# A change to a kernel

A Trainium2 kernel in raw Bass. Each change is traced through the code before it is run; then its result is given, and at the end why.

## The inputs

From the reference program:

~~~python
kernel_name = 'mk_recurrent_d1_jaxref_r8_604d7a'
~~~

The reference program's inputs, by name, type and shape:

~~~text
L0_attn_x: float32 [4, 1024, 128]
L0_attn_ln1_w: float32 [6, 128]
L0_attn_ln1_b: float32 [6, 128]
L0_attn_wq: float32 [6, 128, 128]
L0_attn_wk: float32 [6, 128, 128]
L0_attn_wv: float32 [6, 128, 128]
L0_attn_wo: float32 [6, 128, 128]
L0_attn_bo: float32 [6, 128]
L0_attn_ln2_w: float32 [6, 128]
L0_attn_ln2_b: float32 [6, 128]
L0_attn_w1: float32 [6, 128, 512]
L0_attn_w2: float32 [6, 512, 128]
L0_ffn_router_w: float32 [8, 128]
L0_ffn_router_b: float32 [8]
L0_ffn_expert_w: float32 [8, 128, 128]
L0_ffn_expert_b: float32 [8, 128]
~~~

## The kernel

This version passes the check below. Parts that the changes do not touch are left out, as marked.

~~~python
from contextlib import ExitStack
import concourse.bass as bass
from concourse import mybir
ALU = mybir.AluOpType
ACT = mybir.ActivationFunctionType
AX_X = mybir.AxisListType.X
F32 = mybir.dt.float32
F32R = mybir.dt.float32r
I32 = mybir.dt.int32
U32 = mybir.dt.uint32
BF16 = mybir.dt.bfloat16
EPS = 1e-5
SLOPE = 0.01
def build_program(nc, x_in, ln_params, wq, wk, wv, wo, bo, w1, w2, router_wT, router_b, expert_wT, expert_b, out):
    NBATCH, T, D = x_in.shape
    L = wq.shape[0]
    FF = w1.shape[2]
    E = router_wT.shape[1]
    H = 8
    DH = D // H
    P = 128
    NT = T // P
    HALF = T // 2
    NC = FF // P
    NF = 2 * NC
    assert NBATCH == 4 and D == P and NT == 8 and NC == 4 and E == 8
    with ExitStack() as ctx:
# ... lines 28 to 33 left out
        psT = ps("psT", [P, T])
        psM = ps("psM", [P, T])
        psY = ps("psY", [P, HALF])
        psS = ps("psS", [P, HALF])
        psH = ps("psH", [P, 2, HALF])
        xraw = sb("xraw", [P, NBATCH, T])
        X = sb("X", [P, NBATCH, T])
        gate = sb("gate", [P, NBATCH, T])
        wq_all = sb("wq_all", [P, L, D])
        wk_all = sb("wk_all", [P, L, D])
        wv_all = sb("wv_all", [P, L, D])
        wo_all = sb("wo_all", [P, L, D])
        w1_all = sb("w1_all", [P, L, FF])
        w2_all = sb("w2_all", [P, L, NC, D])
        lnp = sb("lnp", [P, 4, L])
        bo_row = sb("bo_row", [1, L, D])
# ... lines 50 to 67 left out
        xh1 = sb("xh1", [P, 2, T])
        xnT = sb("xnT", [P, T])
# ... lines 70 to 72 left out
        expk = sb("expk", [P, T])
        expkT = sb("expkT", [P, T])
        qmax = sb("qmax", [P, NT * H])
        qsum = sb("qsum", [P, NT * H])
        qrec = sb("qrec", [P, NT * H])
        qe = sb("qe", [P, T])
        qsm = sb("qsm", [P, T])
        qsmT = sb("qsmT", [P, T])
        gT = sb("gT", [P, D])
        ctxT = sb("ctxT", [P, D])
        mix = sb("mix", [P, D])
        bias = sb("bias", [P, L, D])
        xh2 = sb("xh2", [P, T])
        xn2 = sb("xn2", [P, T])
        xn2_hi = sb("xn2_hi", [P, 2, T], F32R)
        xn2_lo = sb("xn2_lo", [P, 2, T], F32R)
        hsl = sb("hsl", [P, 2, HALF])
        hid = sb("hid", [P, NC, HALF])
        Q = 32
        NQ = P // Q
        blocks1 = sb("blocks1", [P, T])
        turned1 = sb("turned1", [P, T])
        turn2 = sb("turn2", [P, 2, T])
# ... lines 96 to 101 stand in the diff
        SLOTS = TT + E
        GROUP = 4
        NGROUP = SLOTS // GROUP
        lg = sb("lg", [P, TT, E])
        lmax = sb("lmax", [P, TT])
        eq = sb("eq", [P, TT, E])
        lmax2 = sb("lmax2", [P, TT])
        le = sb("le", [P, TT, E])
        lsum = sb("lsum", [P, TT])
        top_weight = sb("top_weight", [P, TT])
        onehot = sb("onehot", [P, TT, E], BF16)
        earlier = sb("earlier", [P, P], BF16)
        earlier_f = sb("earlier_f", [P, P])
        every = sb("every", [P, P], BF16)
        ones256 = sb("ones256", [P, TT * E])
        tile_row = sb("tile_row", [P, SLOTS], I32)
        tile_row_f = sb("tile_row_f", [P, SLOTS])
        in_tile = sb("in_tile", [P, E, TT])
        running = sb("running", [P, E, TT])
        count = sb("count", [P, E])
        count_neg = sb("count_neg", [P, E], I32)
        pad_int = sb("pad_int", [P, E], I32)
        pad = sb("pad", [P, E])
# ... lines 125 to 133 left out
        expert_all = turn2[:, :, :].rearrange("p a (e c) -> p (a e) c", c=2 * D)
        zeros = blocks1
        xs_xsT = sb("xs_xsT", [P, 2, GROUP * P])
        xs = xs_xsT[:, 0, :].rearrange("p (g d) -> p g d", d=D)
        xsT = xs_xsT[:, 1, :]
        wb = sb("wb", [P, GROUP, 2 * D])
        ys = sb("ys", [P, GROUP, D])
        bvm = sb("bvm", [P, D])
        sorted_x = nc.dram_tensor("sorted_x", [SLOTS * P, D], F32).ap()
        sorted_y = nc.dram_tensor("sorted_y", [SLOTS * P, D], F32).ap()
        expert_rows = nc.dram_tensor("expert_rows", [E, P, 2 * D], F32).ap()
        WARM_UP = 64
        def expert_tokens(b):
            return (xs_xsT if b % 2 == 0 else wb)[:, :, :].rearrange("p a c -> p (a c)")
        FIRST = 11
        def group_of(s):
            return s - FIRST if 0 <= s - FIRST < NGROUP else None
        S = {}
        def sig(name):
            if name not in S:
                S[name] = sem(name)
            return S[name]
        def wait(eng, name, value):
            if isinstance(value, int) and value <= 0:
# ... lines 158 to 164 stand in the diff
        def pool_subtracts_maxima(n):
            return DIFF_FIRST <= n < DIFF_END
        def by_pool(n):
            return max(0, min(n, STATS_END) - STATS_FIRST)
        def by_vector2(n):
            return n - by_pool(n)
        def by_vector1(n):
            return turned_before1(n) - by_pool(n)
        def turned_before1(n):
# ... lines 174 to 179 stand in the diff
            return n < 2
        def bank_pair(a):
            return a[:, :, :].rearrange("p a t -> p (a t)")
        def attention_bank(n):
            return bank_pair(psH) if in_front(n) else psT[:, :]
        def there(n):
            return 0 <= n < ITEMS
        def parts(n):
            return xn2_hi[:, n % 2, :], xn2_lo[:, n % 2, :]
        def tile(a, t):
            return a[:, t * P:(t + 1) * P]
        def by_head(a):
            return a.rearrange("p (g d) -> p g d", d=DH)
        def over_head(a):
            return a.unsqueeze(2).broadcast_to([P, NT * H, DH])
        def xb(a, b, lo=0, n=T):
            return a[:, b, lo:lo + n]
        def param(k, n):
            return lnp[:, k, n // NBATCH:n // NBATCH + 1]
        def by_block(a):
            return a.rearrange("p (t i d) -> p i t d", i=NQ, d=Q)
        def by_tile(a):
            return a.rearrange("p (j t x) -> p t j x", j=NQ, x=Q)
        def natural(a):
            return a.rearrange("p (t j x) -> p t j x", j=NQ, x=Q)
        block = ctx.enter_context(nc.Block())
        @block.sync
        def _(sp):
            def zero_rows():
                sp.wait_ge(sig("zeros_ready"), 1)
                rows = sorted_x.rearrange("(p r) d -> p (r d)", p=P)
                for k in range(SLOTS // NT):
                    sp.dma_start(rows[:, k * T:(k + 1) * T], zeros[:, :]).then_inc(sig("rows_zeroed"), 16)
            def gather_expert_rows():
                sp.wait_ge(sig("expert_loaded"), 32)
                sp.dma_start(expert_rows.rearrange("e p c -> p e c"), expert_all[:, :, :]) \
                    .then_inc(sig("sorted_rows_out"), 16)
            def rows_of(a, g):
                return a.rearrange("(g s p) d -> p g s d", s=GROUP, p=P)[:, g, :, :]
            def load_group(g):
                sp.dma_start(xs[:, :, :], rows_of(sorted_x, g)).then_inc(sig("sorted_loaded"), 16)
                for k in range(GROUP):
                    e = sp.value_load(tile_expert[0:1, g * GROUP + k:g * GROUP + k + 1], min_val=0, max_val=E - 1)
                    sp.dma_start(wb[:, k, :], expert_rows[bass.ds(e, 1), :, :].rearrange("a p c -> p (a c)")) \
                        .then_inc(sig("sorted_loaded"), 16)
            def groups(s):
                g = group_of(s)
                if g is not None:
                    sp.wait_ge(sig("ys_ready"), g + 1)
                    sp.dma_start(rows_of(sorted_y, g), ys[:, :, :]).then_inc(sig("sorted_rows_out"), 16)
                g = group_of(s + 1)
                if g is not None:
                    if g == 0:
                        sp.wait_ge(sig("sorted_rows_out"), 16)
                        sp.wait_ge(sig("scattered"), 16 * TT)
                        sp.wait_ge(sig("tile_expert_ready"), 1)
                    load_group(g)
            def quadrants(dst, through, name):
# ... lines 238 to 261 stand in the diff
                    sp.dma_start(out[b].rearrange("(p t) d -> p (t d)", p=P), xraw[:, b, :]) \
                        .then_inc(sig("stored"), 16)
                for half in range(2):
                    sp.wait_ge(sig("last_out_ready"), half + 1)
                    cols = slice(half * HALF, (half + 1) * HALF)
                    sp.dma_start(out[NBATCH - 1].rearrange("(p t) d -> p (t d)", p=P)[:, cols],
                                 xraw[:, NBATCH - 1, cols]).then_inc(sig("stored"), 16)
                sp.wait_ge(sig("stored"), 16 * (NBATCH + 1))
            sp.dma_start(xraw[:, 0, :], x_in[0].rearrange("(p t) d -> p (t d)", p=P)) \
                .then_inc(sig("x_first_loaded"), 16)
            sp.dma_start(w1_all[:, 0, :], w1[0]).then_inc(sig("ffn_first_loaded"), 16)
            sp.dma_start(wk_all[:, 0, :], wk[0]).then_inc(sig("first_loaded"), 16)
            sp.dma_start(wq_all[:, 0, :], wq[0]).then_inc(sig("first_loaded"), 16)
            for b in range(1, NBATCH):
                sp.dma_start(xraw[:, b, :], x_in[b].rearrange("(p t) d -> p (t d)", p=P)) \
                    .then_inc(sig(f"x_loaded_{b}"), 16)
                if b == 1:
                    sp.dma_start(wv_all[:, 0, :], wv[0]).then_inc(sig("first_loaded"), 16)
                    sp.dma_start(wo_all[:, 0, :], wo[0]).then_inc(sig("first_loaded"), 16)
            sp.dma_start(w2_all[:, 0, :, :], w2[0].rearrange("(p c) d -> p c d", c=NC)) \
                .then_inc(sig("ffn_first_loaded"), 16)
            for dst, src in ((wk_all, wk), (wq_all, wq), (wv_all, wv), (wo_all, wo)):
                sp.dma_start(dst[:, 1:L, :], src[1:L].rearrange("l p d -> p l d")).then_inc(sig("attn_loaded"), 16)
            sp.dma_start(expert_all[:, :, 0:D], expert_wT).then_inc(sig("expert_loaded"), 16)
            sp.dma_start(expert_all[:, :, D:2 * D],
                         expert_b.rearrange("(a e) d -> a e d", a=1).broadcast_to([P, E, D])) \
                .then_inc(sig("expert_loaded"), 16)
# ... lines 289 to 317 stand in the diff
            def transposes(dst, src):
                for t in range(NT):
                    last = nc.tensor.transpose(tile(dst, t), tile(src, t), ident[:, :])
                return last
            def split_product(dst, hi_w, lo_w, hi_x, lo_x):
                nc.tensor.matmul(dst, hi_w, hi_x, start=True, stop=False)
                nc.tensor.matmul(dst, lo_w, hi_x, start=False, stop=False)
                return nc.tensor.matmul(dst, hi_w, lo_x, start=False, stop=True)
            def first_items_by_feature(b):
                pe.wait_ge(sig("xh1_ready"), xh1_parts(b))
                pe.wait_ge(sig("xh1_half_ready"), b + 1)
                wait(pe, "xnT_ready", b)
                wait(pe, "x1_added", b - 1)
                transposes(bank_pair(psH), xh1[:, b % 2, :]).then_inc(sig("t1_done"), 1)
            def normalised_tiles(b, half):
                pe.wait_ge(sig("x0_ready"), 2 * b + half + 1)
                if half == 0:
                    wait(pe, "lg_ready", b)
                else:
                    pe.wait_ge(sig("xn0T_ready"), 2 * b + 1)
                for t in range(4):
                    last = nc.tensor.transpose(tile(psY, t), xb(gate, b, (4 * half + t) * P, P), ident[:, :])
                last.then_inc(sig("t0_done"), 1)
            def logits(b):
                pe.wait_ge(sig("router_loaded"), 32)
                pe.wait_ge(sig("xn0T_ready"), 2 * b + 2)
                for t in range(NT):
                    last = nc.tensor.matmul(psY[:, t * E:(t + 1) * E], tile(expert_tokens(b), t), rwT[:, :],
                                            start=True, stop=True)
                last.then_inc(sig("logits_done"), 1)
# ... lines 348 to 356 left out
            def turn_rows(g):
                pe.wait_ge(sig("sorted_loaded"), 16 * (GROUP + 1) * (g + 1))
                pe.wait_ge(sig("mix_ready"), FIRST + g - 1)
                for k in range(GROUP):
                    last = nc.tensor.transpose(psS[:, k * P:(k + 1) * P], xs[:, k, :], ident[:, :])
                last.then_inc(sig("xs_turned"), 1)
            def apply_expert(g):
                pe.wait_ge(sig("xsT_ready"), g + 1)
                for k in range(GROUP):
                    last = nc.tensor.matmul(psS[:, k * P:(k + 1) * P], tile(xsT, k), wb[:, k, 0:D], start=True, stop=True)
                last.then_inc(sig("ys_done"), 1)
# ... lines 368 to 371 left out
            def value_bias(l):
# ... lines 373 to 377 left out
                wait(pe, "mix_ready", l)
                nc.tensor.matmul(psS[:, 0:1], wv_all[:, l, :], lnp[:, 1, l:l + 1], start=True, stop=True) \
                    .then_inc(sig("bv_done"), 1)
            def output_bias(l):
                pe.wait_ge(sig("bv_ready"), l + 1)
                nc.tensor.matmul(psS[:, 0:D], bvm[:, :], wo_all[:, l, :], start=True, stop=False)
                nc.tensor.matmul(psS[:, 0:D], eighths[0:1, :], bo_row[:, l, :], start=False, stop=True) \
                    .then_inc(sig("bias_done"), 1)
            def hidden(n, *chunks):
                if not there(n):
                    return
                for i in chunks:
# ... lines 390 to 397 left out
                    wait(pe, "hid_ready", NF * n + i - 1)
# ... lines 399 to 402 left out
            def output(n, *chunks):
                if not there(n):
                    return
                for i in chunks:
# ... lines 407 to 410 left out
                    if c == 0:
                        wait(pe, "y_added", 2 * n + i // NC)
                    for t in range(4):
                        last = nc.tensor.matmul(tile(psY, t), tile(hid[:, c, :], t), w2_all[:, n // NBATCH, c, :],
                                                start=(c == 0 and t == 0), stop=(c == NC - 1), skip_group_check=True)
                    last.then_inc(sig("y_done"), 1)
            def keys(n):
                if there(n):
                    pe.wait_ge(sig("xnT_ready"), n + 1)
                    if n > 0 and in_front(n - 1):
                        pe.wait_ge(sig("expkT_ready"), n)
                    else:
                        wait(pe, "x1_added", n)
                    for h in (0, 1):
                        last = nc.tensor.matmul(psT[:, h * HALF:(h + 1) * HALF], wk_all[:, n // NBATCH, :],
                                                xnT[:, h * HALF:(h + 1) * HALF], start=True, stop=True)
                    last.then_inc(sig("k_done"), 1)
            def queries(n):
                if there(n):
                    pe.wait_ge(sig("xnT_ready"), n + 1)
                    wait(pe, "q_turned", n)
                    if n == 3:
                        pe.wait_ge(sig("place_step"), 2)
                    for h in (0, 1):
                        last = nc.tensor.matmul(psM[:, h * HALF:(h + 1) * HALF], wq_all[:, n // NBATCH, :],
                                                xnT[:, h * HALF:(h + 1) * HALF], start=True, stop=True)
                    last.then_inc(sig("q_done"), 1)
# ... lines 438 to 454 stand in the diff
                if there(n):
                    pe.wait_ge(sig("gT_ready"), n + 1)
                    nc.tensor.matmul(psS[:, 0:D], wv_all[:, n // NBATCH, :], gT[:, :], start=True, stop=True) \
                        .then_inc(sig("ctx_done"), 1)
            def mixing(n):
                if there(n):
                    pe.wait_ge(sig("ctx_ready"), n + 1)
                    nc.tensor.matmul(psS[:, 0:D], ctxT[:, :], wo_all[:, n // NBATCH, :], start=True, stop=True) \
                        .then_inc(sig("mix_done"), 1)
            def attention(n):
# ... lines 465 to 472 stand in the diff
                    last.then_inc(sig("attn_done"), 1)
            def norm2_by_feature(n):
                if n == 0:
                    pe.wait_ge(sig("xh2_ready"), 4)
                    pe.wait_ge(sig("q_turned"), 3)
                else:
                    pe.wait_ge(sig("xh2_ready"), 4 * n + 2)
                    pe.wait_ge(sig("last_xh2_ready"), 1)
                    pe.wait_ge(sig("q_turned"), n + 1)
                transposes(psM, xh2).then_inc(sig("t2_done"), 1)
            warm_up()
            value_bias(0)
            first_items_by_feature(0)
            normalised_tiles(0, 0)
            output_bias(0)
            keys(0)
            queries(0)
            normalised_tiles(0, 1)
            first_items_by_feature(1)
            keys_by_token(0)
            logits(0)
            key_sums(0)
# ... lines 495 to 775 left out
        def _(act):
            def feature_major(b, half):
                act.wait_ge(sig("t0_done"), 2 * b + half + 1)
                wait(act, "logits_done", b - 1)
# ... lines 780 to 784 left out
            def rows_by_feature(g):
                act.wait_ge(sig("xs_turned"), g + 1)
                nc.scalar.activation(xsT[:, :], psS[:, :], ACT.Copy).then_inc(sig("xsT_ready"), 1)
# ... lines 788 to 790 left out
            def slope(n, *chunks):
                if there(n):
                    for i in chunks:
                        act.wait_ge(sig("h_done"), NF * n + i + 1)
                        wait(act, "hid_ready", NF * n + i - 1)
                        nc.scalar.activation(hsl[:, i % 2, :], psH[:, i % 2, :], ACT.Copy, scale=SLOPE) \
                            .then_inc(sig("hsl_ready"), 1)
            def norm1(n, part):
                if there(n):
                    wait(act, "g_done", n - 1)
                    if n < NBATCH:
                        act.wait_ge(sig("both_shift_ready"), n + 1)
                    else:
                        act.wait_ge(sig("ln1_shift"), turned_before1(n) + 1)
                        if n - 2 >= NBATCH:
                            act.wait_ge(sig("blocks1_ready"), turned_before1(n - 2) + 1)
                    for t in (2 * part, 2 * part + 1):
                        if n < NBATCH:
                            src, to, by = xraw, both_shift[:, n, t:t + 1], both_rstd[:, n, t:t + 1]
                        else:
                            src, to, by = X, shift[:, 0, t:t + 1], rstd[:, 0, t:t + 1]
                        last = nc.scalar.activation(tile(xh1[:, n % 2, :], t), xb(src, n % NBATCH, t * P, P),
                                                    ACT.Identity, bias=to, scale=by)
                    last.then_inc(sig("xh1_ready"), 1)
            def norm2(n, part):
                if there(n):
# ... lines 817 to 819 left out
                    wait(act, "blocks2_ready", turned_before2(n))
                    for t in (2 * part, 2 * part + 1):
                        last = nc.scalar.activation(tile(xh2, t), xb(X, n % NBATCH, t * P, P), ACT.Identity,
                                                    bias=shift[:, 1, t:t + 1], scale=rstd[:, 1, t:t + 1])
                    last.then_inc(sig("xh2_ready"), 1)
            def attention_input(n):
                if there(n):
                    wait(act, "k_done", n)
                    wait(act, "q_done", n)
                    if n < NBATCH:
                        act.wait_ge(sig("t1_done"), n + 1)
                        act.wait_ge(sig("param_loaded"), 16 * 2)
                        nc.scalar.activation(xnT[:, :], bank_pair(psH), ACT.Identity, bias=param(1, n),
                                             scale=param(0, n)).then_inc(sig("xnT_ready"), 1)
                    else:
                        act.wait_ge(sig("turned1_ready"), 16 * NQ * (turned_before1(n) + 1))
                        nc.scalar.activation(natural(xnT[:, :]), by_tile(turned1[:, :]), ACT.Identity,
                                             bias=param(1, n), scale=param(0, n)).then_inc(sig("xnT_ready"), 1)
            def hidden_input(n):
                if not there(n):
                    return
                wait(act, "xn2_lo_ready", 2 * n)
                if n == 0 or n == ITEMS - 1:
                    act.wait_ge(sig("t2_done"), 1 if n == 0 else 2)
                    nc.scalar.activation(xn2[:, :], psM[:, :], ACT.Identity, bias=param(3, n), scale=param(2, n)) \
                        .then_inc(sig("xn2_ready"), 1)
                else:
                    act.wait_ge(sig("turned2_ready"), 16 * NQ * (turned_before2(n) + 1))
                    nc.scalar.activation(natural(xn2[:, :]), by_tile(turned2), ACT.Identity, bias=param(3, n),
                                         scale=param(2, n)).then_inc(sig("xn2_ready"), 1)
                act.wait_ge(sig("xn2_ready"), n + 1)
                wait(act, "h_done", NF * (n - 1))
                nc.scalar.activation(parts(n)[0], xn2[:, :], ACT.Copy).then_inc(sig("xn2_hi_ready"), 1)
# ... lines 853 to 864 stand in the diff
                if there(n):
                    act.wait_ge(sig("qe_ready"), n + 1)
                    nc.scalar.activation(qe[:, :], qe[:, :], ACT.Exp).then_inc(sig("expq_ready"), 1)
            act.dma_start(rwT[:, :], router_wT).then_inc(sig("router_loaded"), 16)
            act.dma_start(lnp[:, :, :], ln_params).then_inc(sig("param_loaded"), 16)
            act.dma_start(bo_row[:, :, :], bo.rearrange("l (a d) -> a l d", a=1)).then_inc(sig("param_loaded"), 16)
            norm1(0, 0)
            norm1(0, 1)
            attention_input(0)
            act.dma_start(rb_bc[:, :], router_b.rearrange("(a e) -> a e", a=1).broadcast_to([P, E])) \
                .then_inc(sig("router_loaded"), 16)
            norm1(1, 0)
            norm1(1, 1)
            feature_major(0, 0)
            exp_keys(0)
            feature_major(0, 1)
            attention_input(1)
            keys_by_token(0)
            exp_queries(0)
            feature_major(1, 0)
            exp_keys(1)
            norm1(2, 0)
            feature_major(1, 1)
# ... lines 888 to 1042 left out
            def slot(s):
# ... lines 1044 to 1054 left out
                if s != ITEMS + 1:
                    norm2(s - 2, 2)
                exp_keys(s - 1)
                if s != ITEMS + 1:
# ... lines 1059 to 1115 left out
        def _(dve):
            def tile_statistics(norm, name, src, tiles=range(NT)):
                for t in tiles:
                    last = nc.vector.bn_stats(st[:, norm, t, :], src(t))
                last.then_inc(sig(name + "_st"), 1)
            def token_statistics(norm, name, st_count, count):
# ... lines 1122 to 1129 left out
                nc.vector.tensor_scalar(sdev[:, norm, :], sdev[:, norm, :], 1.0 / D, EPS, ALU.mult, ALU.add) \
# ... lines 1131 to 1134 left out
            def input_statistics(b):
# ... lines 1136 to 1140 left out
                for t in range(NT):
                    last = nc.vector.bn_stats(st[:, k, t, :], xb(xraw, b, t * P, P))
                last.then_inc(sig("in_st"), 1)
# ... lines 1144 to 1151 left out
                nc.vector.tensor_scalar(sdev[:, k, :], sdev[:, k, :], 1.0 / D, None, ALU.mult) \
# ... lines 1153 to 1159 left out
            def first_norm1_half(b):
                dve.wait_ge(sig("both_shift_ready"), b + 1)
                wait(dve, "g_done", b - 1)
                for t in range(NT // 2, NT):
                    last = nc.vector.tensor_scalar(tile(xh1[:, b % 2, :], t), xb(xraw, b, t * P, P),
                                                   both_rstd[:, b, t:t + 1], both_shift[:, b, t:t + 1],
                                                   ALU.mult, ALU.add)
                last.then_inc(sig("xh1_half_ready"), 1)
            def last_norm2_half():
                n = ITEMS - 1
                dve.wait_ge(sig("ln2_shift"), n + 1)
                dve.wait_ge(sig("blocks2_ready"), turned_before2(n))
                for t in range(NT // 2, NT):
                    last = nc.vector.tensor_scalar(tile(xh2, t), xb(X, n % NBATCH, t * P, P), rstd[:, 1, t:t + 1],
                                                   shift[:, 1, t:t + 1], ALU.mult, ALU.add)
                last.then_inc(sig("last_xh2_ready"), 1)
# ... lines 1176 to 1276 left out
            def expert_bias(g):
                dve.wait_ge(sig("ys_done"), g + 1)
                dve.wait_ge(sig("sorted_rows_out"), 16 * (g + 1))
                nc.vector.tensor_tensor(ys[:, :, :], psS[:, :].rearrange("p (k d) -> p k d", d=D), wb[:, :, D:2 * D],
# ... lines 1281 to 1283 left out
            def stage_w1(l):
                wait(dve, "h_done", NF * 4 * l)
# ... lines 1286 to 1291 left out
            def add_y(n, half):
                if there(n) and n < ITEMS - 1:
# ... lines 1294 to 1301 left out
            def gate_last():
# ... lines 1303 to 1305 left out
                dve.wait_ge(sig("xh2_ready"), 4 * (ITEMS - 1) + 2)
                nc.vector.tensor_tensor(X[:, b, :], gate[:, b, :], X[:, b, :], ALU.mult).then_inc(sig("gated"), 1)
            def last_output(half):
# ... lines 1309 to 1311 left out
                dve.wait_ge(sig("y_done"), NF * (ITEMS - 1) + NC * (half + 1))
                nc.vector.tensor_tensor(gate[:, b, cols], gate[:, b, cols], psY[:, :], ALU.mult) \
                    .then_inc(sig("y_added"), 1)
                dve.wait_ge(sig("y_added"), 2 * (ITEMS - 1) + half + 1)
                dve.wait_ge(sig("input_gated"), 1)
                nc.vector.tensor_tensor(xraw[:, b, cols], xraw[:, b, cols], gate[:, b, cols], ALU.add) \
                    .then_inc(sig("last_out_ready"), 1)
            def leaky(n, *chunks):
                if there(n):
                    for i in chunks:
                        dve.wait_ge(sig("hsl_ready"), NF * n + i + 1)
                        wait(dve, "y_done", NF * n + i - 3)
                        nc.vector.tensor_tensor(hid[:, i % NC, :], psH[:, i % 2, :], hsl[:, i % 2, :], ALU.max) \
                            .then_inc(sig("hid_ready"), 1)
            def add_attention(n):
                if there(n):
                    dve.wait_ge(sig("attn_done"), n + 1)
                    if n < NBATCH:
                        dve.wait_ge(sig("x0_ready"), 2 * n + 2)
# ... lines 1331 to 1333 left out
            def statistics2(n):
                if there(n):
                    dve.wait_ge(sig("x1_added"), n + 1)
                    wait(dve, "ln2_shift", n)
# ... lines 1338 to 1340 left out
            def statistics1(n, half):
                if there(n) and n >= NBATCH:
                    wait(dve, "y_added", 2 * (n - NBATCH) + half + 1)
                    wait(dve, "ln1_shift", turned_before1(n))
                    norm1_half(n % NBATCH, half)
            def variances1(n):
                if there(n) and n >= NBATCH:
                    k = turned_before1(n)
                    wait(dve, "ln1_shift", k)
                    if not pool_makes_statistics(n):
                        token_statistics(0, "ln1", 2 * k + 2, by_vector1(n) + 1)
            def blocks_of_norm1(n):
                if there(n) and n >= NBATCH:
                    k = turned_before1(n)
                    dve.wait_ge(sig("xh1_ready"), xh1_parts(n))
                    wait(dve, "through1_ready", 16 * k)
                    if k == 0:
                        dve.wait_ge(sig("rows_zeroed"), 16 * (SLOTS // NT))
                    nc.vector.transpose(blocks1[:, :], by_block(xh1[:, n % 2, :])).then_inc(sig("blocks1_ready"), 1)
            def blocks_of_norm2(n):
                if there(n) and 0 < n < ITEMS - 1:
                    k = turned_before2(n)
                    dve.wait_ge(sig("xh2_ready"), 4 * (n + 1))
                    wait(dve, "through2_ready", 16 * k)
# ... lines 1365 to 1370 stand in the diff
                    nc.vector.tensor_reduce(negkmax[:, n % 2:n % 2 + 1], psT[:, :], AX_X, ALU.max, negate=True) \
                        .then_inc(sig("negkmax_ready"), 1)
            def query_blocks(n):
                if there(n):
                    dve.wait_ge(sig("q_done"), n + 1)
                    wait(dve, "qsm_ready", n)
                    nc.vector.transpose(qe[:, :], psM[:, :]).then_inc(sig("q_turned"), 1)
            def query_maxima(n):
                if there(n):
                    dve.wait_ge(sig("q_turned"), n + 1)
                    wait(dve, "qe_ready", n)
                    nc.vector.tensor_reduce(qmax[:, :], by_head(qe[:, :]), AX_X, ALU.max) \
                        .then_inc(sig("qmax_ready"), 1)
            def query_differences(n):
                if there(n) and not pool_subtracts_maxima(n):
                    dve.wait_ge(sig("qmax_ready"), n + 1)
                    nc.vector.tensor_tensor(by_head(qe[:, :]), by_head(qe[:, :]), over_head(qmax[:, :]),
                                            ALU.subtract).then_inc(sig("qe_ready"), 1)
            def queries_by_feature(n):
                if there(n):
                    dve.wait_ge(sig("qsm_ready"), n + 1)
                    wait(dve, "attn_done", n)
                    nc.vector.transpose(qsmT[:, :], qsm[:, :]).then_inc(sig("qsmT_ready"), 1)
# ... lines 1394 to 1398 left out
            def sum_reciprocals(n):
                if there(n):
                    dve.wait_ge(sig("qsum_ready"), n + 1)
                    nc.vector.reciprocal(qrec[:, :], qsum[:, :]).then_inc(sig("qrec_ready"), 1)
                    dve.wait_ge(sig("expk_ready"), n + 1)
                    nc.vector.reciprocal(krec[:, :], ksum[:, n % 2:n % 2 + 1]).then_inc(sig("krec_ready"), 1)
            def scale_key_sums(n):
                if there(n):
                    dve.wait_ge(sig("g_done"), n + 1)
                    nc.vector.tensor_scalar(gT[:, :], psS[:, 0:D], param(0, n), None, ALU.mult) \
                        .then_inc(sig("gT_ready"), 1)
            def mask_context(n):
                if there(n):
# ... lines 1412 to 1414 left out
                    nc.vector.tensor_tensor(ctxT[:, :], psS[:, 0:D], head_mask[:, :], ALU.mult) \
                        .then_inc(sig("ctx_ready"), 1)
            def finish_mix(n):
                if there(n):
# ... lines 1419 to 1422 left out
                    wait(dve, "attn_done", n)
                    nc.vector.scalar_tensor_tensor(mix[:, :], psS[:, 0:D], krec[:, 0:1], bias[:, n // NBATCH, :],
# ... lines 1425 to 1428 left out
            def value_bias(l):
# ... lines 1430 to 1432 left out
                nc.vector.tensor_scalar(bvm[:, :], eighths[:, :], psS[:, 0:1], None, ALU.mult) \
                    .then_inc(sig("bv_ready"), 1)
            def output_bias(l):
                dve.wait_ge(sig("bias_done"), l + 1)
                nc.vector.tensor_copy(bias[:, l, :], psS[:, 0:D]).then_inc(sig("bias_ready"), 1)
# ... lines 1438 to 1672 left out
            mask_context(8)
            finish_mix(8)
            blocks_of_norm1(9)
            leaky(6, 4)
            leaky(6, 5)
            def slot(s):
                add_y(s - 4, 0)
                statistics1(s, 0)
                if s % NBATCH == 3 and s < ITEMS:
                    stage_w1(s // NBATCH)
                leaky(s - 4, 6)
                leaky(s - 4, 7)
                queries_by_feature(s - 2)
                add_attention(s - 2)
                statistics2(s - 2)
                add_y(s - 4, 1)
                statistics1(s, 1)
                if group_of(s) is not None:
                    expert_bias(group_of(s))
                leaky(s - 3, 0)
                variances1(s)
                key_maxima(s - 1)
                leaky(s - 3, 1)
# ... lines 1696 to 1701 stand in the diff
                query_sums(s - 1)
                scale_key_sums(s - 1)
                sum_reciprocals(s - 1)
                mask_context(s - 1)
                blocks_of_norm1(s)
                leaky(s - 3, 4)
                leaky(s - 3, 5)
                finish_mix(s - 1)
            for s in range(10, 24):
                slot(s)
            add_y(20, 0)
            leaky(20, 6)
            leaky(20, 7)
            queries_by_feature(22)
            add_attention(22)
            statistics2(22)
            leaky(21, 0)
            add_y(20, 1)
            gated(0)
            leaky(21, 1)
            leaky(21, 2)
            query_blocks(23)
            query_maxima(23)
# ... lines 1725 to 1767 left out
        def _(pool):
# ... lines 1769 to 1800 left out
            def small_statistics(norm, name, st_count, count):
# ... lines 1802 to 1809 left out
                nc.gpsimd.tensor_scalar(sdev[:, norm, :], sdev[:, norm, :], 4.0 / D, 4.0 * EPS, ALU.mult, ALU.add) \
# ... lines 1811 to 1845 left out
            def normalise_input(b, half):
                pool.wait_ge(sig("in_shift"), b + 1)
                for t in range(half * NT // 2, (half + 1) * NT // 2):
                    last = nc.gpsimd.tensor_scalar(xb(gate, b, t * P, P), xb(xraw, b, t * P, P),
                                                   rstd[:, 2 + b, t:t + 1], shift[:, 2 + b, t:t + 1],
                                                   ALU.mult, ALU.add)
                last.then_inc(sig("x0_ready"), 1)
            def scatter(tiles):
                pool.wait_ge(sig("row_ready"), 1)
                pool.wait_ge(sig("x0_ready"), 2 * NBATCH)
# ... lines 1856 to 1866 left out
            def weigh(b):
                pool.wait_ge(sig(f"gathered_{b}"), 16 * NT)
                pool.wait_ge(sig("top_weight_ready"), 1)
                by_tile = gate[:, b, :].rearrange("p (t d) -> p t d", d=D)
                nc.gpsimd.tensor_tensor(by_tile, by_tile,
                                        top_weight[:, b * NT:(b + 1) * NT].unsqueeze(2).broadcast_to([P, NT, D]),
# ... lines 1873 to 1884 left out
            def deviations2(n):
                if there(n):
                    wait(pool, "xh2_ready", 4 * n)
# ... lines 1888 to 1892 left out
            def deviations1(n):
                if there(n) and n >= NBATCH:
                    k = turned_before1(n)
                    if k > 0:
                        pool.wait_ge(sig("xh1_ready"), xh1_parts(n - 1))
                    if pool_makes_statistics(n):
                        small_statistics(0, "ln1", 2 * k + 2, by_pool(n) + 1)
                        reciprocal_half_deviations(0, "ln1", by_pool(n) + 1, k + 1)
                    else:
                        reciprocal_deviations(0, "ln1", by_vector1(n) + 1, k + 1)
            def query_differences(n):
                if there(n) and pool_subtracts_maxima(n):
                    pool.wait_ge(sig("qmax_ready"), n + 1)
                    nc.gpsimd.tensor_tensor(by_head(qe[:, :]), by_head(qe[:, :]), over_head(qmax[:, :]),
                                            ALU.subtract).then_inc(sig("qe_ready"), 1)
            def scale_queries(n):
                if there(n):
                    pool.wait_ge(sig("qrec_ready"), n + 1)
                    wait(pool, "qsmT_ready", n)
                    nc.gpsimd.tensor_tensor(by_head(qsm[:, :]), by_head(qe[:, :]), over_head(qrec[:, :]), ALU.mult) \
                        .then_inc(sig("qsm_ready"), 1)
            def move_rows(s, quarter):
                if 6 <= s < 10:
                    scatter(range(8 * (s - 6) + 2 * quarter, 8 * (s - 6) + 2 * quarter + 2))
                if 21 <= s < 25:
                    gather(range(8 * (s - 21) + 2 * quarter, 8 * (s - 21) + 2 * quarter + 2))
            def add_last_input():
                pool.wait_ge(sig("gated"), 3)
                nc.gpsimd.tensor_tensor(xraw[:, NBATCH - 1, :], xraw[:, NBATCH - 1, :], X[:, NBATCH - 1, :], ALU.add) \
# ... lines 1922 to 1927 stand in the diff
            identity()
            heads()
            half_negative()
            first_deviations(0)
            input_deviations(0)
            normalise_input(0, 0)
            first_deviations(1)
            normalise_input(0, 1)
            no_rows()
            input_deviations(1)
            normalise_input(1, 0)
            normalise_input(1, 1)
            input_deviations(2)
            query_differences(0)
            scale_queries(0)
            rows_of_tiles()
            first_deviations(2)
            normalise_input(2, 0)
            normalise_input(2, 1)
            first_deviations(3)
            deviations2(0)
            query_differences(1)
            scale_queries(1)
# ... lines 1951 to 2013 left out
            def slot(s):
                move_rows(s, 0)
                move_rows(s, 1)
                if s % NBATCH == 3 and s < ITEMS:
# ... lines 2018 to 2026 left out
                if s == ITEMS - 1:
# ... lines 2028 to 2052 left out
def kernel(**inputs):
# ... lines 2054 to 2058 left out
    laid_out = {
        "x": a["attn_x"],
        "ln_params": _np.stack([a[f"attn_{k}"].T for k in ("ln1_w", "ln1_b", "ln2_w", "ln2_b")], axis=1),
        "wq": a["attn_wq"], "wk": a["attn_wk"], "wv": a["attn_wv"], "wo": a["attn_wo"], "bo": a["attn_bo"],
        "w1": a["attn_w1"], "w2": a["attn_w2"],
        "router_wT": a["ffn_router_w"].T, "router_b": a["ffn_router_b"],
# ... lines 2065 to 2068 left out
    for name, value in laid_out.items():
        value = _np.ascontiguousarray(value)
        arrays[f"in_{name}_dram"] = value
        args.append(nc.dram_tensor(f"in_{name}_dram", value.shape, _mybir.dt.from_np(value.dtype),
                                   kind="ExternalInput").ap())
    for i, (shape, dtype) in enumerate(_OUTS):
        dt = _mybir.dt.from_np(_np.dtype(dtype))
        args.append(nc.dram_tensor(f"out_{i}_dram", shape, dt, kind="ExternalOutput").ap())
# ... lines 2077 to 2079 left out
~~~

## The check

Each version is built for the chip and then run in the instruction-level simulator with its race detector on. The run must end, and the outputs must be finite and agree with the reference within bounds. A version can fail by a data race, a semaphore race, a deadlock, NaN or inf, wrong values, a read of memory that it has not written, or a refusal by the build. The simulator fills memory that was never written with NaN and refuses most reads of bytes that still belong to an earlier tile. The race detector takes semaphore waits and drains, with what follows from them, as order. Queue order serves between TensorE's matmuls and transposes, except in the row-tile case below; on another engine it does not order a compute instruction's write after an earlier compute instruction's read, whatever the distance. It also counts as data races, when nothing orders them, two engines on one PSUM bank and 32-partition quadrant, reads included; two matmuls from different row tiles of one tiling mode into one bank and quadrant; and two Pool instructions in which different Q7 cores both read or both write the same 16 partitions, the cores being counted from each operand's start partition. A wait on an engine's compute instruction covers its earlier compute instructions. Most reads of SBUF or PSUM bytes last written under another tensor's name are refused, padding included.

## Change 1, to the kernel above

~~~diff
--- before.py
+++ after.py
@@ -96,6 +96,8 @@
         blocks2, turned2 = turn2[:, 0, :], turn2[:, 1, :]
         through1 = nc.dram_tensor("through1", [P, T], F32).ap()
         through2 = nc.dram_tensor("through2", [P, T], F32).ap()
+        blocksk = xraw[:, 0, :]
+        throughk = nc.dram_tensor("throughk", [P, T], F32).ap()
         rwT = sb("rwT", [P, E])
         rb_bc = sb("rb_bc", [P, E])
         TT = NBATCH * NT
@@ -158,7 +160,7 @@
                 return
             eng.wait_ge(sig(name), value)
         ITEMS = NBATCH * L
-        STATS_FIRST, STATS_END = 10, 19
+        STATS_FIRST, STATS_END = 10, 20
         DIFF_FIRST, DIFF_END = 10, 20
         def pool_makes_statistics(n):
             return STATS_FIRST <= n < STATS_END
@@ -174,6 +176,13 @@
             return max(0, min(n, ITEMS) - NBATCH)
         def turned_before2(n):
             return max(0, min(n, ITEMS - 1) - 1)
+        TURNED_FIRST, TURNED_END = 10,20
+        def attention_turned(n):
+            return TURNED_FIRST <= n < TURNED_END
+        def turned_before_a(n):
+            return max(0, min(n, TURNED_END) - TURNED_FIRST)
+        def by_tensor_before(n):
+            return n - turned_before_a(n)
         def xh1_parts(n):
             return 2 * min(n + 1, NBATCH) + 4 * max(0, n + 1 - NBATCH)
         def in_front(n):
@@ -238,24 +247,46 @@
                 for i in range(NQ):
                     sp.dma_start(dst[i * Q:(i + 1) * Q, :].rearrange("d (j x) -> d j x", j=NQ),
                                  through.rearrange("(j d) (i x) -> i d j x", j=NQ, i=NQ)[i]).then_inc(sig(name), 16)
-            def feature_major1(n):
+            def store_blocks1(n):
                 if there(n) and n >= NBATCH:
                     k = turned_before1(n)
                     sp.wait_ge(sig("blocks1_ready"), k + 1)
                     wait(sp, "turned1_ready", 16 * NQ * k)
                     sp.dma_start(through1, blocks1[:, :]).then_inc(sig("through1_ready"), 16)
+            def load_turned1(n):
+                if there(n) and n >= NBATCH:
+                    k = turned_before1(n)
                     sp.wait_ge(sig("through1_ready"), 16 * (k + 1))
                     wait(sp, "xnT_ready", n)
                     quadrants(turned1, through1, "turned1_ready")
-            def feature_major2(n):
+            def store_blocks2(n):
                 if there(n) and 0 < n < ITEMS - 1:
                     k = turned_before2(n)
                     sp.wait_ge(sig("blocks2_ready"), k + 1)
                     wait(sp, "turned2_ready", 16 * NQ * k)
                     sp.dma_start(through2, blocks2).then_inc(sig("through2_ready"), 16)
+            def load_turned2(n):
+                if there(n) and 0 < n < ITEMS - 1:
+                    k = turned_before2(n)
                     sp.wait_ge(sig("through2_ready"), 16 * (k + 1))
                     wait(sp, "xn2_ready", n)
                     quadrants(turned2, through2, "turned2_ready")
+            def store_blocksk(n):
+                if attention_turned(n):
+                    k = turned_before_a(n)
+                    sp.wait_ge(sig("blocksk_ready"), k + 1)
+                    wait(sp, "turnedk_ready", 16 * NQ * k)
+                    sp.dma_start(throughk, blocksk).then_inc(sig("throughk_ready"), 16)
+            def load_turnedk(n):
+                if attention_turned(n):
+                    k = turned_before_a(n)
+                    sp.wait_ge(sig("throughk_ready"), 16 * (k + 1))
+                    wait(sp, "g_done", n)
+                    quadrants(expkT, throughk, "turnedk_ready")
+            def load_input_again(b):
+                wait(sp, "throughk_ready", 16 * turned_before_a(ITEMS))
+                sp.dma_start(xraw[:, b, :], x_in[b].rearrange("(p t) d -> p (t d)", p=P)) \
+                    .then_inc(sig("input_again"), 16)
             def store_output():
                 for b in range(NBATCH - 1):
                     sp.wait_ge(sig("out_ready"), b + 1)
@@ -289,29 +320,48 @@
             zero_rows()
             sp.dma_start(w1_all[:, 1:L, :], w1[1:L].rearrange("l p f -> p l f")).then_inc(sig("ffn_loaded"), 16)
             gather_expert_rows()
-            feature_major2(1)
-            feature_major2(2)
-            feature_major1(4)
-            feature_major2(3)
-            feature_major1(5)
+            store_blocks2(1)
+            load_turned2(1)
+            store_blocks2(2)
+            load_turned2(2)
+            store_blocks1(4)
+            load_turned1(4)
+            store_blocks2(3)
+            load_turned2(3)
+            store_blocks1(5)
+            load_turned1(5)
             for l in range(1, L):
                 sp.dma_start(w2_all[:, l, :, :], w2[l].rearrange("(p c) d -> p c d", c=NC)) \
                     .then_inc(sig("ffn_loaded"), 16)
-            feature_major1(6)
-            feature_major2(4)
-            feature_major2(5)
-            feature_major1(7)
-            feature_major1(8)
-            feature_major2(6)
-            feature_major2(7)
-            feature_major1(9)
+            store_blocks1(6)
+            load_turned1(6)
+            store_blocks2(4)
+            load_turned2(4)
+            store_blocks2(5)
+            load_turned2(5)
+            store_blocks1(7)
+            load_turned1(7)
+            store_blocks1(8)
+            load_turned1(8)
+            store_blocks2(6)
+            load_turned2(6)
+            store_blocks2(7)
+            load_turned2(7)
+            store_blocks1(9)
+            load_turned1(9)
             def slot(s):
                 groups(s)
-                feature_major2(s - 2)
-                feature_major1(s)
+                store_blocks2(s - 2)
+                load_turned2(s - 2)
+                store_blocksk(s - 1)
+                load_turnedk(s - 1)
+                store_blocks1(s)
+                load_turned1(s)
             for s in range(10, 24):
                 slot(s)
-            feature_major2(22)
+            load_input_again(0)
+            store_blocks2(22)
+            load_turned2(22)
             store_output()
         @block.tensor
         def _(pe):
@@ -438,17 +488,22 @@
             def keys_by_token(n):
                 if there(n):
                     pe.wait_ge(sig("expk_ready"), n + 1)
-                    transposes(psT, expk).then_inc(sig("tk_done"), 1)
+                    if not attention_turned(n):
+                        transposes(psT, expk).then_inc(sig("tk_done"), 1)
             def key_sums(n):
                 if there(n):
-                    pe.wait_ge(sig("expkT_ready"), n + 1)
+                    if attention_turned(n):
+                        pe.wait_ge(sig("turnedk_ready"), 16 * NQ * (turned_before_a(n) + 1))
+                    else:
+                        pe.wait_ge(sig("expkT_ready"), by_tensor_before(n) + 1)
                     wait(pe, "mix_ready", n)
                     if n < L:
                         pe.wait_ge(sig("bias_ready"), n + 1)
                     if group_of(n + 1) is not None:
                         pe.wait_ge(sig("ys_ready"), group_of(n + 1) + 1)
                     for t in range(NT):
-                        last = nc.tensor.matmul(psS[:, 0:D], tile(xh1[:, n % 2, :], t), tile(expkT, t),
+                        e = by_tile(expkT[:, :])[:, t] if attention_turned(n) else tile(expkT, t)
+                        last = nc.tensor.matmul(psS[:, 0:D], tile(xh1[:, n % 2, :], t), e,
                                                 start=(t == 0), stop=(t == NT - 1))
                     last.then_inc(sig("g_done"), 1)
             def context(n):
@@ -465,8 +520,10 @@
                 if there(n):
                     pe.wait_ge(sig("mix_ready"), n + 1)
                     pe.wait_ge(sig("qsmT_ready"), n + 1)
-                    if not in_front(n):
-                        pe.wait_ge(sig("expkT_ready"), n + 1)
+                    if attention_turned(n):
+                        pe.wait_ge(sig("expk_ready"), n + 1)
+                    elif not in_front(n):
+                        pe.wait_ge(sig("expkT_ready"), by_tensor_before(n) + 1)
                     for t in range(NT):
                         last = nc.tensor.matmul(tile(attention_bank(n), t), tile(qsmT, t), mix[:, :],
                                                 start=True, stop=True)
@@ -853,12 +910,13 @@
             def exp_keys(n):
                 if there(n):
                     act.wait_ge(sig("negkmax_ready"), n + 1)
-                    wait(act, "tk_done", n)
+                    wait(act, "tk_done", by_tensor_before(n))
+                    wait(act, "blocksk_ready", turned_before_a(n))
                     nc.scalar.activation(expk[:, :], psT[:, :], ACT.Exp, bias=negkmax[:, n % 2:n % 2 + 1],
                                          accum_out=ksum[:, n % 2:n % 2 + 1]).then_inc(sig("expk_ready"), 1)
             def keys_by_token(n):
-                if there(n):
-                    act.wait_ge(sig("tk_done"), n + 1)
+                if there(n) and not attention_turned(n):
+                    act.wait_ge(sig("tk_done"), by_tensor_before(n) + 1)
                     wait(act, "g_done", n)
                     nc.scalar.activation(expkT[:, :], psT[:, :], ACT.Copy).then_inc(sig("expkT_ready"), 1)
             def exp_queries(n):
@@ -1365,6 +1423,16 @@
                     if k == 0:
                         dve.wait_ge(sig("sorted_rows_out"), 16)
                     nc.vector.transpose(blocks2, by_block(xh2[:, :])).then_inc(sig("blocks2_ready"), 1)
+            def blocks_of_keys(n):
+                if attention_turned(n):
+                    k = turned_before_a(n)
+                    dve.wait_ge(sig("expk_ready"), n + 1)
+                    if k == 0:
+                        dve.wait_ge(sig("x0_ready"), 2)
+                        dve.wait_ge(sig("xh1_ready"), xh1_parts(0))
+                    else:
+                        dve.wait_ge(sig("throughk_ready"), 16 * k)
+                    nc.vector.transpose(blocksk, by_block(expk[:, :])).then_inc(sig("blocksk_ready"), 1)
             def key_maxima(n):
                 if there(n):
                     dve.wait_ge(sig("k_done"), n + 1)
@@ -1696,6 +1764,7 @@
                 query_blocks(s - 1)
                 query_maxima(s - 1)
                 query_differences(s - 1)
+                blocks_of_keys(s - 1)
                 blocks_of_norm2(s - 2)
                 leaky(s - 3, 2)
                 leaky(s - 3, 3)
@@ -1922,6 +1991,8 @@
                     .then_inc(sig("input_gated"), 1)
             def add_input(b, count):
                 pool.wait_ge(sig("gated"), count)
+                if b == 0:
+                    pool.wait_ge(sig("input_again"), 16)
                 nc.gpsimd.tensor_tensor(xraw[:, b, :], xraw[:, b, :], gate[:, b, :], ALU.add) \
                     .then_inc(sig("out_ready"), 1)
             ranks()
~~~

### Trace

1. Hunks in order.
 - `blocksk = xraw[:, 0, :]` and a DRAM tensor `throughk` are added.
 - `STATS_END` goes from 19 to 20.
 - `TURNED_FIRST, TURNED_END = 10,20` and the helpers `attention_turned`, `turned_before_a`, `by_tensor_before` are added.
 - SP: `feature_major1/2` are split into store and load. `store_blocksk`, `load_turnedk` (semaphores `throughk_ready`, `turnedk_ready`) and `load_input_again` (`input_again`) are new. The call lists follow.
 - PE: `keys_by_token` skips its transposes for turned items. `key_sums` waits on `turnedk_ready` and reads `by_tile(expkT)[:, t]`. `attention` waits on `expk_ready`.
 - ACT: counts of `tk_done` change, `blocksk_ready` is waited for, and the copy to `expkT` is skipped.
 - DVE: `blocks_of_keys` is added, writing `xraw[:, 0, :]` from `expk`.
 - Pool: `add_input(0)` waits for `input_again`.

2. SP split. Each old call becomes its store followed at once by its load, with the same waits and order: `store_blocks1(4)`, `load_turned1(4)` and so on. In the slot the only insertion is the pair for item s-1. The four new semaphore names are small beside the 256 on the core, of which some are reserved.

3. Does the new layout give the same `expkT`? `expk` has features on partitions, (j x), and columns (t, token), token = (i d). `by_block` reorders the columns to (i t d), and the 32x32 block transpose gives partition (j d), columns (i t x). `quadrants` copies column group i of `throughk` to partitions 32i..32i+31 with columns (j, t x). So partition 32i+d is the token within the tile, and columns are (j t x), feature 32j+x. `by_tile` views this as p t j x; `[:, t]` is [128, 4, 32], the 128 features of tile t in order. The product over tokens with `tile(xh1[:, n % 2, :], t)` is unchanged in value.

4. Is the strided moving operand legal? Partitions come from dim 0 and the later dims step elements: j steps 256, x steps 1. That agrees with the Trainium skill's SBUF page, by which only dim 0 reaches partitions. The output is `psS[:, 0:D]`, 128 fp32, inside one bank. The operand has three dims and the output two, but both have 128 elements per partition. Whether the builder insists on equal dims is not printed; this is a residual risk. In the passing code a DVE transpose already takes a four-dim input with a two-dim output, which shows nothing for matmul.

5. First use of `xraw[:, 0, :]` as scratch, n=10, k=0. Earlier readers: `normalise_input(0, *)` on Pool, two increments of `x0_ready`, and the wait is 2. ACT `norm1(0,0)` and `norm1(0,1)`: `xh1_parts(0)` = 2, and the wait is 2. DVE's own `bn_stats` and `first_norm1_half(0)`: queue order is not enough on DVE, but `xh1_half_ready` is waited for by PE before `t1_done`. ACT waits for that before `xnT_ready`, PE's `keys(0)` waits for that, and DVE's `key_maxima(0)` waits for `k_done`. The chain closes, and earlier DVE reads are covered with it.

6. Reuse of `blocksk`. For k=1 (n=11) DVE waits `throughk_ready` ≥ 16; for k=9 (n=19), ≥ 144. Each is the completed store of the previous block. SP's store waits `blocksk_ready` ≥ k+1 and `turnedk_ready` ≥ 64k, so `throughk` is not overwritten under its readers. The loads wait `throughk_ready` ≥ 16(k+1).
 The page on DMA warns that two DMAs in flight on one semaphore can meet a wait together. Here stores are serial, and the four loads of a batch are waited for only at their full total, 64(k+1), with the next batch later. No intermediate count is used.

7. `expkT` hand-over. At n=10, `load_turnedk` waits `g_done` ≥ 10, so `key_sums(9)` has read ACT's copy. At n=11 it waits for 11. At n=20 ACT's `keys_by_token` waits `g_done` ≥ 20, after the last turned read. Safe in both directions.

8. Counts. `tk_done` and `expkT_ready` now reach 10 after item 9, then 11 at item 20. `by_tensor_before(10)` = 10; (15) = 15-5 = 10; (20) = 10, plus 1 gives 11. `exp_keys(11)` waits `tk_done` ≥ 10 and `blocksk_ready` ≥ 1; `exp_keys(20)` waits `blocksk_ready` ≥ 10. So `expk` is never overwritten before its reader is done. `keys(1)` and `keys(2)` wait on `expkT_ready` 1 and 2, unaffected.

9. Removed order on `psT`. Previously the transposes and ACT's copy stood between `exp_keys` and `attention`. Now `attention(n)` waits `expk_ready` ≥ n+1, meaning ACT has read `psT`. DVE's `key_maxima` read it before `negkmax_ready`, which ACT awaited. `keys(n+1)` still waits `x1_added`. No engine is left on those banks.

10. Other orders that went through the removed copy: `ksum[n % 2]` is read by DVE in `sum_reciprocals(n-2)`, ahead of `key_maxima(n)`, whose `negkmax_ready` gates `exp_keys(n)`. `xh1` for `key_sums(n)` is ordered through `blocks1`, `turned1`, `xnT`, `k_done`, `expk` and `blocksk`. Both close.

11. Is there a cycle in slot s? DVE reaches `blocks_of_keys(s-1)` after `key_maxima(s-1)`, which is what `exp_keys(s-1)` needs. ACT reaches `exp_keys(s-1)` right after `norm2(s-2, 2)`, and the following DVE instruction `blocks_of_norm2(s-2)` needs all four parts of `norm2(s-2)` anyway. So the new DVE wait asks for nothing later.

12. SP in slot s: `groups(s)` needs `ys_ready`, from `expert_bias` earlier in DVE's slot. `store_blocks2(s-2)` needs the instruction just after `blocks_of_keys`. `load_turned2(s-2)` needs `xn2_ready` s-2, that is item s-3, whose `leaky(s-3, 0)` precedes `key_maxima` on DVE. Then comes the key pair. `store_blocks1(s)` needs `blocks_of_norm1(s)`, which DVE issues after `scale_key_sums(s-1)`; SP has already issued the key loads by then. PE's `key_sums(s-1)` already requires `ys_ready` of the same group, so the SP wait adds no backward edge. With the reverse SP order there would have been a cycle; the printed order has none. Slots 11 to 20 serve n=10..19.

13. End of the kernel. `load_input_again(0)` waits `throughk_ready` ≥ 160 = 16·10, so the last store has read `blocksk`. `add_input(0)` waits `input_again` 16 before reading. SP gets there after `load_turned1(23)`, which needs `blocks_of_norm1(23)`; DVE's `gated(0)` stands after slot 23, so Pool's wait does not close a loop. The batch index 0 matches `x_in[0]`, so the residual input is restored. `add_last_input` uses batch 3 only.

14. `STATS_END` = 20. Item 19 moves to Pool: `by_pool(19)+1` = 10. At n=20 `by_vector1` = 16-10 = 6, and DVE has made items 4 to 9, six, so the next is the seventh. `variances1(19)` is skipped by the same predicate. The `deviations2` body and the norm-2 statistics are partly left out; the printed helpers they would share are consistent.

15. Weighing. Every counter and reuse closes. The riskiest new access is DVE's write over `xraw[:, 0, :]`, closed by `dve.wait_ge(sig("x0_ready"), 2)` with `xh1_parts(0)`, and at the end by `input_again`. What remains is the builder's view of the three-dim moving operand and the unprinted lines. The forecast is that the version passes.

Verdict before the run: it passes the check (chance of passing: 82 in 100).

### Result

The version passed the check.

## Why change 1 passed

A near version deadlocked:

~~~text
DeadlockException: Deadlock detected!
simulate(): machine quiescent with 9 timeline(s) still parked — deadlock:
  Core 0: PE waits for SP, SP waits for DVE, DVE waits for PE.
  Core 0: PE is stuck at I-2483 (EventSemaphore, just before kernel.py:506): turnedk_ready (Sem127) is 0 and must be >= 64. SP I-356 (DMACopy, kernel.py:248) would add 16, but comes 9 instructions after I-344, where SP is stuck; 39 more instructions would add to it.
[cut]
~~~

From that version to this one:

~~~diff
--- before.py
+++ after.py
@@ -354,8 +354,8 @@
                 store_blocks2(s - 2)
                 load_turned2(s - 2)
+                store_blocksk(s - 1)
+                load_turnedk(s - 1)
                 store_blocks1(s)
                 load_turned1(s)
-                store_blocksk(s - 1)
-                load_turnedk(s - 1)
             for s in range(10, 24):
                 slot(s)
~~~

The riskiest place was SP's queue, where each wait holds everything behind it. PE's `key_sums(s - 1)` waits for `turnedk_ready`, and SP's `load_turnedk(s - 1)` supplies that. DVE issues `blocks_of_norm1(s)` after `scale_key_sums(s - 1)`, which waits for `g_done` from that same `key_sums(s - 1)`. SP's `store_blocks1(s)` waits for `blocks1_ready` from `blocks_of_norm1(s)`. The key pair must therefore stand ahead of `store_blocks1(s)`, and here it does.

The near version had it behind. Its message shows the ring PE, SP, DVE, PE. PE waits for `turnedk_ready` at 0 against 64, which is 16·NQ·(0+1) with NQ = 4, so the first turned item, n = 10 in slot 11. SP would add to it from I-356, behind its stuck I-344. One such DMA plus 39 more is 40, the four copies for each of ten items. The message as cut does not name I-344's semaphore; it is likely the wait of `store_blocks1(11)`, on `blocks1_ready` ≥ 8.

The rule comes from the code and the message: an SP wait blocks the later DMAs on its queue. The other orders hold too: `blocksk` is reused only after `throughk_ready`, and `xraw[:, 0, :]` is reloaded before `add_input(0)` reads it.

The trace in hindsight. The deciding step was 12, which walked SP's slot in order and stated that the reverse SP order would have made a cycle; the near version's run shows that cycle. Recounted: `by_tensor_before(15)` = 10, `by_vector1(20)` = 16 - 10 = 6, `throughk_ready` 160 = 16·10. Step 4 left open whether the builder takes the three-dim moving operand; the pass settles that for the build and the simulator, not for a chip run. Step 11 relied on the last part of `norm2(s - 2)` standing behind `exp_keys(s - 1)` on ACT, and step 14 on the norm-2 statistics; both touch left-out lines.

To carry over. When a new store and load pair is put on a DMA queue that already carries waits, follow each wait ahead of it back to its producer, and check that the producer does not need the data of the new load.
